# GNN message-passing layer followed by a routed expert feed-forward block

A Trainium2 kernel in raw Bass, and a series of changes to it. Each change is traced through the code, then its result is given.

The kernel gives each engine its own instruction stream and orders the streams with counted semaphores, several of which start with credit. The edge phase runs `n_pass` passes of `SB` steps; a step handles 625 edges in five lanes, one PSUM bank per lane: PE forms the edge product in `bank[j]`, DVE adds the gathered node rows, ACT applies Relu into `msg`, and PE folds `msg` with a one-hot matrix into `bank[6 + b]`. ACT copies that sum out, PE transposes it back into the same bank, and DVE adds it into `aggT`. The last 24 steps of a pass also multiply finished 250-column chunks of `aggT` by the first layer's weights, through the high and low halves in `part16`. Batch norms, the second layer, a residual, a second layernorm, gating and the experts follow.

## The inputs

The reference program's inputs, by name, type and shape:

~~~text
x: float32 [1250, 512]
src: int32 [21250]
dst: int32 [21250]
edge_attr_64: float32 [21250, 64]
L0_gnn_W_e: float32 [64, 512]
L0_gnn_b_e: float32 [512]
L0_gnn_W1: float32 [512, 1024]
L0_gnn_b1: float32 [1024]
L0_gnn_g1: float32 [1024]
L0_gnn_beta1: float32 [1024]
L0_gnn_W2: float32 [1024, 512]
L0_gnn_b2: float32 [512]
L0_gnn_g2: float32 [512]
L0_gnn_beta2: float32 [512]
L0_gnn_eps: float32 []
L0_ffn_gate_weight: float32 [512, 16]
L0_ffn_w1: float32 [16, 512, 512]
L0_ffn_b1: float32 [16, 512]
L0_ffn_w2: float32 [16, 512, 512]
L0_ffn_b2: float32 [16, 512]
~~~

## The kernel

This version passes the check below. Parts that the changes do not touch are left out, as marked.

~~~python
from contextlib import ExitStack
import concourse.bass as bass
from concourse import mybir
ALU = mybir.AluOpType
ACT = mybir.ActivationFunctionType
AX = mybir.AxisListType
F32 = mybir.dt.float32
F16 = mybir.dt.float16
I32 = mybir.dt.int32
U32 = mybir.dt.uint32
INPUTS = ["x", "src", "dst", "edge_attr_64", "L0_gnn_W_e", "L0_gnn_b_e", "L0_gnn_W1", "L0_gnn_b1", "L0_gnn_g1",
          "L0_gnn_beta1", "L0_gnn_W2", "L0_gnn_b2", "L0_gnn_g2", "L0_gnn_beta2", "L0_gnn_eps",
          "L0_ffn_gate_weight", "L0_ffn_w1", "L0_ffn_b1", "L0_ffn_w2", "L0_ffn_b2"]
def gnn_ffn_kernel(nc, x, src, dst, edge_attr, W_e, b_e, W1, b1, g1, beta1, W2, b2, g2, beta2, eps,
                   gate_w, fw1, fb1, fw2, fb2, out):
    N, H = x.shape
    E, ED = edge_attr.shape
    P = 125
    NT = N // P
    HK = H // 128
    J = 5
    SB = E // (P * J)
    XG = 2
    WIN = 64
    NWIN = -(-N // WIN)
    NPAD = N + WIN
    H2 = W1.shape[1]
    F1 = H2 // 128
    EX = gate_w.shape[1]
    K = N // EX * 2
    KH = K // 2
    LN_EPS = BN_EPS = 1e-5
    W_SCALE = 64.0
    CH = [(0, 375), (375, 375), (750, 500)]
    ZC = 250
    ZPARTS = 3
    ZSTEPS = 8
    ZHEAD = SB - ZPARTS * ZSTEPS
    YC = [(0, 250), (250, 375), (625, 625)]
    SOON = 5
    BITS = 30
    DIGIT = 3
    ROUNDS = 5
    LANES = 1 << DIGIT
    FAR = 1000.0
    A_SCALE = 1024.0
    E_SCALE = 8.0
    RING = 4
    CREDIT = RING * J
    XR = 4
    YR = 3
    RH = 6
# ... lines 53 to 59 left out
    SPRAY = ((0, 112), (112, P))
# ... lines 61 to 66 left out
    with ExitStack() as ctx:
        def sb(name, shape, dt):
            return ctx.enter_context(nc.sbuf_tensor(name, shape, dt))
        def sem(name):
            return ctx.enter_context(nc.semaphore(name))
        bank = [ctx.enter_context(nc.psum_tensor(f"bank{i}", [128, 512], F32)) for i in range(8)]
        node_rows = nc.dram_tensor("node_rows", (N, H), F32).ap()
        token_rows = nc.dram_tensor("token_rows", (N, H), F32).ap()
        def part(j):
            return j // 2
        def edges_landed(w, i):
            slot = i % SB % RING
            uses = SB // RING + (slot < SB % RING)
            return slot, w * (32 * uses) + (32 * uses + 32 if i >= SB else i // RING * 32 + 32)
        def rows_landed(w, i, j):
            n = 1 + (part(j) < 2)
            uses = SB // RING + (i % RING < SB % RING)
            return w * (16 * n * uses) + (i // RING + 1) * (16 * n)
# ... lines 85 to 95 left out
        def edge_take(parts, words):
            nonlocal edge_words
            edge_words += words
            return edge_home[0:parts, edge_words - words:edge_words]
# ... lines 100 to 129 left out
        ones16 = sb("ones16", [128, 128], F16)
        zeros = sb("zeros", [128, 256], F32)
        iota_win = sb("iota_win", [P, WIN], F32)
        iota_slot = sb("iota_slot", [P, K], F16)
        eps1 = sb("eps1", [128, 1], F32)
        idle = sb("idle", [128, 12], F32)
        stats = sb("stats", [P, NT, 6], F32)
        mean_var = sb("mean_var", [P, NT, 2], F32)
        rstd = sb("rstd", [P, NT], F32)
        shift_mean = sb("shift_mean", [P, NT], F32)
        std = sb("std", [P, NT], F32)
        vecA = sb("vecA", [3 * F1 + 3 * HK, 128], F32)
        vecB = sb("vecB", [2 * EX * HK, 128], F32)
        colA = sb("colA", [128, 3 * F1 + 3 * HK], F32)
        colB = sb("colB", [128, 2 * EX * HK], F32)
        st1 = sb("st1", [128, F1, 1 + ZPARTS, 6], F32)
        mv1 = sb("mv1", [128, F1, 2], F32)
        st2 = sb("st2", [128, HK, 3, 6], F32)
        mv2 = sb("mv2", [128, HK, 2], F32)
# ... lines 149 to 191 left out
        def row(r, j):
            return rows[:, r * J + j, :] if r < 2 else late_rows[r - 2][:, j, :]
# ... lines 194 to 196 left out
        def take(parts, words):
            nonlocal o
            o += words
            return big[0:parts, o - words:o]
# ... lines 201 to 220 left out
        def z1_of(f, n0, nn):
            return z1_parts[f][:, n0:n0 + nn] if n0 < ZPARTS * ZC else z1T[:, f, n0:n0 + nn]
        def h1_16(f, n0, nn):
            return z1T[:, f, n0:n0 + nn].bitcast(F16).rearrange("p (w n) -> p w n", w=2)
# ... lines 225 to 240 left out
        down16 = [pair16[1][:, b, :, :] for b in range(2)]
        xn2 = aggT[0:P, :, :].rearrange("p k n -> p (k n)")[:, 0:NT * H].rearrange("p (t h) -> p t h", t=NT)
        x16T = big[:, NT * H:NT * H + NT * HK * P].bitcast(F16).rearrange("p (t w k n) -> p t w k n", t=NT, w=2, n=P)
        affT = z2T[:, 0, :]
        at_least = z2T[:, 1, :]
        logitsT = rows_z2[0:2 * EX, 2 * N + NT * 128:3 * N + NT * 128]
        assert 3 * N + NT * 128 <= NT * H
        aff_lanes = rows_z2[0:P, 2 * N:2 * N + NT * 128].rearrange("p (t e l) -> p t e l", t=NT, e=EX)
        picked = bank[1][0:KH, 320:326]
        b1c, g1c, be1c = (colA[:, i * F1:(i + 1) * F1] for i in range(3))
        b2c, g2c, be2c = (colA[:, 3 * F1 + i * HK:3 * F1 + (i + 1) * HK] for i in range(3))
        x_in = [sem(f"x_in{g}") for g in range(NT // XG)]; dst_in = sem("dst_in"); src_in = sem("src_in"); params_in = sem("params_in"); vec_in = sem("vec_in")
        w1_in = sem("w1_in"); w2_in = sem("w2_in");
        iotas = sem("iotas"); consts = sem("consts")
        mv_ready = sem("mv_ready"); hot_clear = sem("hot_clear"); std_ready = sem("std_ready"); xn_ready = sem("xn_ready")
        be_hi = sem("be_hi"); norm_ready = sem("norm_ready"); tab_out = sem("tab_out")
        xt_ps = sem("xt_ps"); xt_sb = [sem(f"xt_sb{i}") for i in range(2)]; eps_ready = sem("eps_ready");
        ends_f_ready = sem("ends_f_ready"); ends_ps = sem("ends_ps"); src_i_ready = sem("src_i_ready"); base_ready = sem("base_ready"); pass_step = sem("pass_step"); base_ps = sem("base_ps")
        out_count = sem("out_count"); out_ps = sem("out_ps"); pass_ready = sem("pass_ready")
# ... lines 260 to 262 left out
        row_in = [[sem(f"row_in{r}{c}") for c in "abc"] for r in range(RING)]
        edge_hi = sem("edge_hi"); edge_lo = sem("edge_lo"); edge_tr = sem("edge_tr"); edge_cp = sem("edge_cp")
        edge_ps = sem("edge_ps"); row_used = sem("row_used"); msg_ready = sem("msg_ready"); folded = sem("folded")
        rel_ready = sem("rel_ready"); acc_done = sem("acc_done"); sum_out = sem("sum_out"); sum_turned = sem("sum_turned")
        pool_turn = sem("pool_turn"); agg_ready = sem("agg_ready")
        z1_ps = sem("z1_ps"); z1_sb = sem("z1_sb"); part_hi = sem("part_hi"); part_lo = sem("part_lo"); part_ps = sem("part_ps"); part_sb = sem("part_sb"); bn1_mv = sem("bn1_mv"); bn1_sd = sem("bn1_sd")
        bn1_ready = sem("bn1_ready"); h1_ready = sem("h1_ready")
        z2_ps = sem("z2_ps"); z2_sb = sem("z2_sb"); bn2_mv = sem("bn2_mv"); bn2_sd = sem("bn2_sd")
        bn2_ready = sem("bn2_ready"); y_ready = sem("y_ready"); y_ps = sem("y_ps"); x2_ready = sem("x2_ready")
        xn2_ready = sem("xn2_ready")
        rows_out = sem("rows_out"); x2_out = sem("x2_out"); xt2_ps = sem("xt2_ps"); xt2_hi = sem("xt2_hi"); xt2_sb = sem("xt2_sb"); logitT_ps = sem("logitT_ps"); logitT_sb = sem("logitT_sb")
        logit_ps = sem("logit_ps"); lsub_ready = sem("lsub_ready"); exp_ready = sem("exp_ready")
        search = sem("search"); aff_ready = sem("aff_ready"); affT_ps = sem("affT_ps"); affT_ready = sem("affT_ready")
        kept = sem("kept"); kth_ps = sem("kth_ps"); count_ps = sem("count_ps")
        above_ready = sem("above_ready"); above_ps = sem("above_ps"); taken_ready = sem("taken_ready")
        taken_ps = sem("taken_ps");
        pick_ready = sem("pick_ready"); pick_ps = sem("pick_ps"); idx_ready = sem("idx_ready")
        xg_in = [sem(f"xg_in{b}") for b in range(XR)]
        ew_in = [[sem(f"ew_in{b}{m}") for m in range(2)] for b in range(RH)]
# ... lines 282 to 291 left out
        def _(sp):
            for g in range(NT // XG):
                for r0, r1 in SPRAY:
                    sp.dma_start(xs[r0:r1, g * XG:(g + 1) * XG, :],
                                 x_t[r0:r1, g * XG:(g + 1) * XG, :]).then_inc(x_in[g], 16)
            def load_edges(i):
                for r0, r1 in SPRAY:
                    sp.dma_start(edge[i % RING][r0:r1].rearrange("p j c -> p (j c)"), ea_t[i, r0:r1, :]
                                 ).then_inc(edge_in[i % RING], 16)
            for half_rows in (slice(0, ED), slice(ED, 2 * ED)):
                sp.dma_start(We32[half_rows, :], W_e).then_inc(params_in, 16)
# ... lines 303 to 305 left out
            for g in range(NT // XG):
                sp.wait_ge(xn_ready, (g + 1) * XG)
                for r0, r1 in SPRAY:
                    sp.dma_start(by_tile(node_rows)[r0:r1, g * XG:(g + 1) * XG, :],
                                 xn[r0:r1, g * XG:(g + 1) * XG, :]).then_inc(tab_out, 16)
            load_edges(1)
            o = 0
# ... lines 313 to 318 left out
            for k in range(HK):
                sp.dma_start(W1_32[:, k, :], W1_t[:, k, :]).then_inc(w1_in, 16)
            sp.wait_ge(pass_ready, 1)
            n_pass = sp.value_load(n_pass_i[0:1, 0:1], min_val=1, max_val=2 + NWIN)
# ... lines 323 to 328 left out
            def load_expert(e, m):
                w = (fw1_t, fw2_t)[m]
                sp.dma_start(e_raw[e % RH][:, m, :].rearrange("p (k f) -> p k f", k=HK), w[e]
                             ).then_inc(ew_in[e % RH][m], 16)
            def reload(e):
                sp.wait_ge(h_ps, (e - RH) * HK + HK)
                load_expert(e, 0)
                sp.wait_ge(down_lo, (e - RH + 1) * HK)
                load_expert(e, 1)
# ... lines 338 to 424 left out
            def scatter_end(e):
                pool.wait_ge(y_out[e % 2], e // 2 * 32 + 32)
                pool.sem_inc(scattered, 1)
# ... lines 428 to 442 left out
        def _(act):
# ... lines 444 to 446 left out
            def load_table(func):
                act.activation(idle[:, loads[0]:loads[0] + 1], ones[:, 0:1], func)
                loads[0] += 1
# ... lines 450 to 452 left out
            def deviations(g):
                act.wait_ge(mv_ready, g + 1)
                act.activation(std[:, g * XG:(g + 1) * XG], mean_var[:, g * XG:(g + 1) * XG, 1], ACT.Sqrt,
                               bias=LN_EPS).then_inc(std_ready, 1)
            def normalise(g):
                act.wait_ge(norm_ready, g + 1)
                for t in range(g * XG, (g + 1) * XG):
                    act.activation(xn[:, t, :], xs[:, t, :], ACT.Identity, scale=rstd[:, t:t + 1],
                                   bias=shift_mean[:, t:t + 1]).then_inc(xn_ready, 1)
            deviations(0)
            for g in range(NT // XG):
# ... lines 464 to 466 left out
            act.wait_ge(params_in, 64)
            act.activation(be_high, be, ACT.Copy, scale=E_SCALE).then_inc(be_hi, 1)
            act.activation(We_hi[:], We32[:], ACT.Copy, scale=E_SCALE).then_inc(We_hi_ready, 1)
            act.wait_ge(edge_in[0], 32)
            act.activation(edge_hl[0][:, :, 0, :], edge[0], ACT.Copy).then_inc(edge_hi, 1)
            act.wait_ge(eps_ready, 1)
            for t in range(0, NT, 2):
                act.wait_ge(xt_ps, t + 1)
                act.activation(aggT[:, :, t * P:(t + 1) * P],
                               bank[t % 2][:, 0:HK * P].rearrange("p (k n) -> p k n", k=HK),
                               ACT.Copy, scale=eps1[:, 0:1]).then_inc(xt_sb[0], 1)
            def edge_columns(b):
                turned = bank[5][:].bitcast(F16)[:, 0:J * 128].rearrange("p (j c) -> p j c", j=J)
                act.activation(edge_T[b][:, :, 0:P], turned[:, :, 0:P], ACT.Copy)
                act.activation(edge_hi_T[b][0:ED, :, 0:P], turned[0:ED, :, 0:P], ACT.Copy).then_inc(edge_cp, 1)
            act.wait_ge(edge_tr, 2)
            edge_columns(0)
            act.wait_ge(edge_in[1], 32)
            act.activation(edge_hl[1][:, :, 0, :], edge[1], ACT.Copy).then_inc(edge_hi, 1)
            act.wait_ge(vec_in, 16 * 9)
            act.activation(gate16[:, :, 0, :], gate_s[:], ACT.Copy, scale=W_SCALE).then_inc(gate_hi, 1)
            act.wait_ge(pass_ready, 1)
            n_pass = act.value_load(n_pass_i[0:1, 0:1], min_val=1, max_val=2 + NWIN)
            def sum_copy(n, b):
                act.wait_ge(folded, n * J + 2 * J)
                act.wait_ge(sum_turned, n + 1)
                act.activation(fold_sum[:], bank[6 + b][:, 0:H // 2], ACT.Copy, scale=1.0 / E_SCALE).then_inc(sum_out, 1)
            def W1_high(k):
                act.activation(W1_16[:, 0, k, :], W1_32[:, k, :], ACT.Copy, scale=W_SCALE).then_inc(W1_hi, 1)
            def part_high(w, c):
                act.wait_ge(acc_done, w * SB + (c * ZSTEPS + ZHEAD))
                act.activation(part16[:, 0, :, :], aggT[:, :, c * ZC:(c + 1) * ZC], ACT.Copy).then_inc(part_hi, 1)
            def part_copy(w, q, b):
                c, f = divmod(q, F1)
                act.wait_ge(part_ps, w * (ZPARTS * F1) + (q + 1))
                act.activation(z1_parts[f][:, c * ZC:(c + 1) * ZC], bank[6 + b][:, H // 2:H // 2 + ZC], ACT.Identity,
                               scale=1.0 / W_SCALE, bias=b1c[:, f:f + 1]).then_inc(part_sb, 1)
            def step(w, i):
                n, b = w * SB + i, i % 2
                to, landed = edges_landed(w, i + 2)
                sum_copy(n, 1 - b)
                for j in range(J):
                    if j == 1 and i >= ZHEAD:
                        part_copy(w, i - ZHEAD, b)
                    if j == 3:
                        act.wait_ge(edge_tr, n + 3)
                        edge_columns(1 - b)
                    act.wait_ge(row_used, CREDIT + n * J + j + 1)
                    act.wait_ge(folded, n * J + j + 1)
                    act.activation(msg[:, b * J + j, :], bank[j][0:P, :], ACT.Relu).then_inc(msg_ready, 1)
                act.wait_ge(edge_in[to], landed)
                act.wait_ge(edge_tr, n + 2)
                act.activation(edge_hl[b][:, :, 0, :], edge[to], ACT.Copy).then_inc(edge_hi, 1)
                c, u = divmod(i + 1 - ZHEAD, ZSTEPS)
                if u == 0 and 0 <= c < ZPARTS:
                    part_high(w, c)
                if ZHEAD - 2 - HK <= i < ZHEAD - 2:
                    if i == ZHEAD - 2 - HK:
                        act.wait_ge(w1_in, 16 * HK)
                    W1_high(i - (ZHEAD - 2 - HK))
            act.wait_ge(vec_ps, 3)
            run_steps(act, n_pass, SB, step)
            sum_copy(n_pass * SB, 1)
            def add_bias_1(f):
                n0, nn = CH[2]
                act.wait_ge(z1_ps, f + 1)
                act.activation(z1T[:, f, n0:n0 + nn], bank[f][:, 0:nn], ACT.Identity,
                               scale=1.0 / W_SCALE, bias=b1c[:, f:f + 1]).then_inc(z1_sb, 1)
            def W2_high(f):
                act.activation(W2_16[:, 0, f, :], W2_raw[:, f * H:(f + 1) * H], ACT.Copy,
                               scale=W_SCALE).then_inc(W2_hi, 1)
            def bn1_deviations(i):
                f0, f1 = (0, SOON) if i == 0 else (SOON, F1)
                act.wait_ge(bn1_mv, i + 1)
                act.activation(bn_sd[:, 0, f0:f1], mv1[:, f0:f1, 1], ACT.Sqrt, bias=BN_EPS).then_inc(bn1_sd, 1)
            def silu_1(q):
                (n0, nn), f = CH[q // F1], q % F1
                act.wait_ge(bn1_ready, 1 if f < SOON else 2)
                if q >= 4:
                    act.wait_ge(h1_lo, q - 3)
                act.activation(silu[q % 4][:, 0:nn], z1_of(f, n0, nn), ACT.Silu,
                               scale=bn_sc[:, 0, f:f + 1], bias=bn_bi[:, 0, f:f + 1]).then_inc(h1_ready, 1)
            n0, nn = CH[2]
            act.wait_ge(agg_ready, 1)
            for k in range(HK):
                act.activation(h16[:, 0, k, :], aggT[:, k, n0:n0 + nn], ACT.Copy).then_inc(h_hi, 1)
            act.wait_ge(w2_in, 16 * F1)
            for f in range(3):
# ... lines 555 to 573 left out
            act.wait_ge(bn2_mv, 1)
            act.activation(bn_sd[:, 1, 0:HK], mv2[:, :, 1], ACT.Sqrt, bias=BN_EPS).then_inc(bn2_sd, 1)
            load_table(ACT.Silu)
            act.wait_ge(bn2_ready, 1)
            for n0, nn in YC:
                for f in range(HK):
                    act.activation(z2T[:, f, n0:n0 + nn], z2T[:, f, n0:n0 + nn], ACT.Silu,
                                   scale=bn_sc[:, 1, f:f + 1], bias=bn_bi[:, 1, f:f + 1]).then_inc(y_ready, 1)
            load_table(ACT.Sqrt)
            def deviations_2(g):
                act.wait_ge(mv_ready, NT // XG + g + 1)
                act.activation(std[:, g * NT // 2:(g + 1) * NT // 2],
                               mean_var[:, g * NT // 2:(g + 1) * NT // 2, 1], ACT.Sqrt,
                               bias=LN_EPS).then_inc(std_ready, 1)
            def logits_copy(c):
                cols = slice(c * 4 * P, min((c + 1) * 4, NT) * P)
                act.wait_ge(logitT_ps, c + 1)
                act.activation(logitsT[:, cols], bank[3 + c][0:2 * EX, 0:cols.stop - cols.start],
                               ACT.Copy).then_inc(logitT_sb, 1)
            deviations_2(0)
            for t in range(NT):
                act.wait_ge(xt2_ps, t + 1)
                act.activation(x16T[:, t, 0, :, :], bank[t % 3][:, 0:HK * P].rearrange("p (k n) -> p k n", k=HK),
                               ACT.Copy).then_inc(xt2_hi, 1)
                if t == 3:
                    deviations_2(1)
            for c in range(3):
                logits_copy(c)
            load_table(ACT.Exp)
            act.wait_ge(lsub_ready, 1)
            act.activation(lexp[:], lsub[:], ACT.Exp, scale=1.0 / W_SCALE).then_inc(exp_ready, 1)
            load_table(ACT.Gelu_apprx_tanh)
            act.wait_ge(affT_ps, 1)
            for c, n in ((1, 4), (2, 2)):
                act.activation(affT[:, c * 4 * P:(c * 4 + n) * P], bank[c][:, 0:n * P],
                               ACT.Copy).then_inc(affT_ready, 1)
            def columns(e):
                act.wait_ge(xT_ps, e * 2 + 2)
                act.activation(xT[e % 2][:, :, 0:KH], bank[0][:, 0:HK * KH].rearrange("p (k c) -> p k c", k=HK),
                               ACT.Copy).then_inc(xT_sb, 1)
            def gelu(e, half):
                act.wait_ge(h_ps, e * HK + half * 2 + 2)
                for f in (half * 2, half * 2 + 1):
                    act.activation(h32[e % 2][:, f, :], bank[2 + half][:, f % 2 * K:(f % 2 + 1) * K],
                                   ACT.Gelu_apprx_tanh,
                                   bias=colB[:, e * HK + f:e * HK + f + 1]).then_inc(gelu_ready, 1)
                act.wait_ge(gelu_ready, e * HK + half * 2 + 2)
                act.activation(hT[e % 2][:, 0, half * 2:half * 2 + 2, :], h32[e % 2][:, half * 2:half * 2 + 2, :],
                               ACT.Copy).then_inc(h_high, 1)
            def down_high(e):
                act.wait_ge(ew_in[e % RH][1], e // RH * 16 + 16)
                if e >= 2:
                    act.wait_ge(yT_ps, (e - 1) * HK)
                for c in range(HK):
                    cols = slice(c * H, (c + 1) * H)
                    act.activation(down16[e % 2][:, 0, cols], e_raw[e % RH][:, 1, cols], ACT.Copy,
                                   scale=W_SCALE).then_inc(down_hi, 1)
            def weigh(e):
                if e >= YR:
                    act.wait_ge(scattered, e - YR + 1)
                act.wait_ge(gat_ready, e + 1)
                act.wait_ge(yt_ps, e * 2 + 2)
                act.activation(yw[e % YR][:, 1, :], bank[7][0:KH, :], ACT.Copy,
                               scale=gat[:, e, 1:2]).then_inc(yw_ready[1], 1)
            def expert(e):
                gelu(e, 0)
# ... lines 640 to 656 left out
        def _(dve):
            steps = [0]
            def then(ins):
                steps[0] += 1
                ins.then_inc(dve_step, 1)
                dve.wait_ge(dve_step, steps[0])
            def layernorm_stats(source, ready, g, between=None):
                tiles = range(g * NT // 2, (g + 1) * NT // 2)
                for t in tiles:
                    if between:
                        between(t)
                    last = dve.bn_stats(stats[:, t, :], source[:, t, :])
                then(last)
                for t in tiles:
                    last = dve.bn_aggr(mean_var[:, t, :], stats[:, t, :])
                last.then_inc(ready, 1)
            def layernorm_rows(source, to, ready, g):
                t0, t1 = g * NT // 2, (g + 1) * NT // 2
                dve.wait_ge(std_ready, NT // XG + g + 1)
                then(dve.reciprocal(rstd[:, t0:t1], std[:, t0:t1]))
                for t in range(t0, t1):
                    dve.tensor_scalar(to[:, t, :], source[:, t, :], mean_var[:, t, 0:1], rstd[:, t:t + 1],
                                      ALU.subtract, ALU.mult).then_inc(ready, 1)
# ... lines 680 to 685 left out
            def by_lane(bk):
                return bk[0:P, 0:J * SB].rearrange("p (j s) -> p s j", j=J)
# ... lines 688 to 696 left out
            def norm_terms(g):
                cols = slice(g * XG, (g + 1) * XG)
                dve.wait_ge(std_ready, g + 1)
                then(dve.reciprocal(rstd[:, cols], std[:, cols]))
                dve.scalar_tensor_tensor(out=shift_mean[:, cols], in0=mean_var[:, cols, 0], scalar=-1.0,
                                         in1=rstd[:, cols], op0=ALU.mult, op1=ALU.mult).then_inc(norm_ready, 1)
# ... lines 703 to 766 left out
            def node_columns(t):
                dve.wait_ge(xt_ps, t + 1)
                dve.tensor_scalar(aggT[:, :, t * P:(t + 1) * P],
                                  bank[t % 2][:, 0:HK * P].rearrange("p (k n) -> p k n", k=HK),
                                  eps1[:, 0:1], None, ALU.mult).then_inc(xt_sb[1], 1)
            def edge_low(i):
                dve.wait_ge(edge_hi, i + 1)
                dve.tensor_tensor(edge_hl[i][:, :, 1, :], edge[i], edge_hl[i][:, :, 0, :],
                                  ALU.subtract).then_inc(edge_lo, 1)
# ... lines 776 to 785 left out
            edge_low(1)
            dve.tensor_scalar(before16[:], diff[:], 0.0, None, ALU.is_gt).then_inc(consts, 1)
            then(dve.tensor_scalar(lane_low[:], lane_diff[:], -float(LANES), None, ALU.is_gt))
            dve.scalar_tensor_tensor(out=lane_block[:], in0=lane_diff[:], scalar=0.0, in1=lane_low[:],
                                     op0=ALU.is_le, op1=ALU.mult).then_inc(consts, 1)
            then(dve.tensor_scalar(lane_bits[:], lane_bits[:], LANES - 1, BITS - DIGIT, ALU.bitwise_and,
                                   ALU.logical_shift_left))
# ... lines 793 to 796 left out
            dve.scalar_tensor_tensor(out=gate16[:, :, 1, :], in0=gate_s[:], scalar=W_SCALE,
                                     in1=gate16[:, :, 0, :], op0=ALU.mult, op1=ALU.subtract).then_inc(gate_lo, 1)
            dve.wait_ge(xt_sb[0], NT // 2)
            dve.wait_ge(zero_ps, 1)
            dve.wait_ge(pass_ready, 1)
            n_pass = dve.value_load(n_pass_i[0:1, 0:1], min_val=1, max_val=2 + NWIN)
            def accumulate(k, b):
                base = dve.value_load(base_i[0:1, bass.ds(k + 1, 1)], min_val=0, max_val=N - 1)
                window = aggT[:, :, bass.ds(base, WIN)]
                window = window.rearrange("p (a k) n -> p a k n", a=2)
                return dve.tensor_tensor(window, bank[6 + b][:, 0:HK * WIN]
                                         .rearrange("p (k a n) -> p a k n", k=HK // 2, a=2), window, ALU.add)
            def W1_low(w, k):
                dve.wait_ge(W1_hi, w * HK + (k + 1))
                dve.scalar_tensor_tensor(out=W1_16[:, 1, k, :], in0=W1_32[:, k, :], scalar=W_SCALE,
                                         in1=W1_16[:, 0, k, :], op0=ALU.mult, op1=ALU.subtract).then_inc(W1_lo, 1)
            def part_low(w, c):
                dve.wait_ge(part_hi, w * ZPARTS + (c + 1))
                dve.tensor_tensor(part16[:, 1, :, :], aggT[:, :, c * ZC:(c + 1) * ZC], part16[:, 0, :, :],
                                  ALU.subtract).then_inc(part_lo, 1)
            def part_statistics(w, q):
                c, f = divmod(q, F1)
                dve.wait_ge(part_sb, w * (ZPARTS * F1) + (q + 3))
                dve.bn_stats(st1[:, f, c, :], z1_parts[f][:, c * ZC:(c + 1) * ZC])
            def step(w, i):
                n, b = w * SB + i, i % 2
                dve.tensor_scalar(rel[b][:], dst_f[:, i, :], shift[:, bass.ds(n, 1)], None,
                                  ALU.subtract).then_inc(rel_ready, 1)
                dve.wait_ge(rel_ready, n + 1)
                dve.wait_ge(folded, n * J + J)
                dve.tensor_tensor(onehot[b][:], rel[b][:].unsqueeze(2).to_broadcast([P, J, WIN]),
                                  iota_win[:].unsqueeze(1).to_broadcast([P, J, WIN]),
                                  ALU.is_equal)
                dve.tensor_copy(dst_f[:, i, :], dst_left[:, i, :])
                for j in range(J):
                    dve.wait_ge(edge_ps, n * J + j + 1)
                    dve.wait_ge(row_in[i % RING][part(j)], rows_landed(w, i, j))
                    dve.scalar_tensor_tensor(out=bank[j][0:P, :], in0=row(i % RING, j), scalar=E_SCALE,
                                             in1=bank[j][0:P, :], op0=ALU.mult, op1=ALU.add).then_inc(row_used, 1)
                dve.wait_ge(sum_turned, n + 2)
                dve.wait_ge(acc_done, n + 1)
                accumulate(n, 1 - b).then_inc(acc_done, 1)
                if i >= ZHEAD:
                    part_statistics(w, i - ZHEAD)
                dve.wait_ge(edge_hi, n + 3)
                dve.tensor_tensor(edge_hl[b][:, :, 1, :], edge[edges_landed(w, i + 2)[0]],
                                  edge_hl[b][:, :, 0, :], ALU.subtract).then_inc(edge_lo, 1)
                c, u = divmod(i + 1 - ZHEAD, ZSTEPS)
                if u == 0 and 0 <= c < ZPARTS:
                    part_low(w, c)
                if ZHEAD - 2 - HK <= i < ZHEAD - 2:
                    W1_low(w, i - (ZHEAD - 2 - HK))
            run_steps(dve, n_pass, SB, step)
            dve.wait_ge(sum_turned, n_pass * SB + 2)
            dve.wait_ge(acc_done, n_pass * SB + 1)
            accumulate(n_pass * SB, 1).then_inc(agg_ready, 1)
            n0, nn = CH[2]
            dve.wait_ge(h_hi, HK)
            dve.tensor_tensor(h16[:, 1, :, :], aggT[:, :, n0:n0 + nn], h16[:, 0, :, :], ALU.subtract).then_inc(h_lo, 1)
            def W2_low(f):
                dve.wait_ge(W2_hi, f + 1)
                dve.scalar_tensor_tensor(out=W2_16[:, 1, f, :], in0=W2_raw[:, f * H:(f + 1) * H],
                                         scalar=W_SCALE, in1=W2_16[:, 0, f, :], op0=ALU.mult,
                                         op1=ALU.subtract).then_inc(W2_lo, 1)
            def z1_statistics(f):
                n0, nn = CH[2]
                dve.wait_ge(z1_sb, f + 1)
                then(dve.bn_stats(st1[:, f, ZPARTS, :], z1T[:, f, n0:n0 + nn]))
                last = dve.bn_aggr(mv1[:, f, :], st1[:, f, :, :].rearrange("p c s -> p (c s)"))
                if f in (SOON - 1, F1 - 1):
                    last.then_inc(bn1_mv, 1)
            def coefficients(i, k0, k, mv, g, beta, sd_sem, landed, ready):
                dve.wait_ge(sd_sem, landed)
                then(dve.reciprocal(bn_rs[:, i, k0:k], bn_sd[:, i, k0:k]))
                then(dve.tensor_tensor(bn_sc[:, i, k0:k], bn_rs[:, i, k0:k], g[:, k0:k], ALU.mult))
                then(dve.tensor_tensor(bn_ms[:, i, k0:k], bn_sc[:, i, k0:k], mv[:, k0:k, 0], ALU.mult))
                dve.tensor_tensor(bn_bi[:, i, k0:k], beta[:, k0:k], bn_ms[:, i, k0:k], ALU.subtract).then_inc(ready, 1)
# ... lines 874 to 882 left out
            def bias_2(c):
                n0, nn = CH[c]
                for d in range(HK):
                    q = c * HK + d
                    dve.wait_ge(z2_ps, q + 1)
                    dve.tensor_scalar(z2T[:, d, n0:n0 + nn], bank[q % 8][:, 0:nn], 1.0 / W_SCALE, b2c[:, d:d + 1],
                                      ALU.mult, ALU.add).then_inc(z2_sb, 1)
                    dve.wait_ge(z2_sb, q + 1)
                    last = dve.bn_stats(st2[:, d, c, :], z2T[:, d, n0:n0 + nn])
# ... lines 892 to 910 left out
            split_h1(1)
            bias_2(0)
            split_h1(2)
            bias_2(1)
            bias_2(2).then_inc(bn2_mv, 1)
            coefficients(1, 0, HK, mv2, g2c, be2c, bn2_sd, 1, bn2_ready)
            def add_x(t):
                dve.wait_ge(x_in[t // XG], 64)
                dve.wait_ge(y_ps, t + 1)
                dve.tensor_tensor(xs[:, t, :], xs[:, t, :], bank[t % 8][0:P, :], ALU.add).then_inc(x2_ready, 1)
            def add_ahead(t):
                add_x(t + 1)
                dve.wait_ge(x2_ready, t + 1)
            add_x(0)
            layernorm_stats(xs, mv_ready, 0, between=add_ahead)
            for t in range(NT // 2 + 1, NT):
                add_x(t)
            layernorm_rows(xs, xn2, xn2_ready, 0)
            def x16T_low(t):
                dve.wait_ge(xt2_hi, t + 1)
                dve.tensor_tensor(x16T[:, t, 1, :, :], bank[t % 3][:, 0:HK * P].rearrange("p (k n) -> p k n", k=HK),
                                  x16T[:, t, 0, :, :], ALU.subtract).then_inc(xt2_sb, 1)
            def first_lows(t):
                for i in {7: (0, 1), 9: (2,)}.get(t, ()):
                    x16T_low(i)
            dve.wait_ge(x2_ready, NT)
            layernorm_stats(xs, mv_ready, 1, between=first_lows)
            x16T_low(3)
            layernorm_rows(xs, xn2, xn2_ready, 1)
            for t in range(4, NT):
                x16T_low(t)
            dve.wait_ge(logit_ps, 1)
            parts = bank[7][0:P, 0:NT * 2 * EX].rearrange("p (t w e) -> p t w e", t=NT, w=2)
            then(dve.tensor_copy(logits[:], parts[:, :, 1, :]))
            then(dve.tensor_tensor(logits[:], parts[:, :, 0, :], logits[:], ALU.add))
            then(dve.tensor_reduce(lmax[:], logits[:], AX.X, ALU.max))
            dve.tensor_tensor(lsub[:], logits[:], lmax[:].unsqueeze(2).to_broadcast([P, NT, EX]),
                              ALU.subtract).then_inc(lsub_ready, 1)
# ... lines 949 to 962 left out
            with dve.Fori(0, BITS // DIGIT // ROUNDS) as turn:
              for u in range(ROUNDS):
# ... lines 965 to 969 left out
                dve.wait_ge(search, i * 6 + 2)
                dve.tensor_scalar(keep[:], reached[:], float(K), None, ALU.is_ge).then_inc(kept, 1)
                dve.tensor_scalar(lane_bits[:], lane_bits[:], DIGIT, None,
                                  ALU.logical_shift_right).then_inc(search, 1)
                dve.wait_ge(count_ps, i + 1)
                dve.tensor_scalar(digit[:], bank[3][:, 0:1], -1.0, None, ALU.add).then_inc(search, 1)
                dve.wait_ge(search, i * 6 + 4)
                dve.scalar_tensor_tensor(out=kth_bits[:], in0=digit[:], scalar=place[:, 0:1], in1=kth_bits[:],
                                         op0=ALU.logical_shift_left, op1=ALU.bitwise_or).then_inc(search, 1)
                dve.tensor_scalar(place[:], place[:], -float(DIGIT), None, ALU.add).then_inc(search, 1)
                dve.wait_ge(search, i * 6 + 6)
            dve.wait_ge(kth_ps, 1)
            then(dve.tensor_copy(kth[:], bank[3][0:P, 128:256].rearrange("p (e l) -> p e l", l=LANES)[:, :, 0]))
            def per_token(v):
                return v.unsqueeze(1).to_broadcast([P, NT, EX])
# ... lines 985 to 997 left out
            def choose(e):
                if e >= 2:
                    dve.wait_ge(pick_ps, e - 1)
                for t in range(NT):
                    last = dve.tensor_scalar(pick[e % 2][:, t, :], iota_slot[:], slot[:, e, t:t + 1],
                                             None, ALU.is_equal)
                last.then_inc(pick_ready, 1)
# ... lines 1005 to 1012 left out
            def columns(e):
                dve.wait_ge(xT_ps, e * 2 + 1)
                dve.tensor_copy(xT[e % 2][:, :, KH:K], bank[1][:, 0:HK * KH].rearrange("p (k c) -> p k c", k=HK)
                                ).then_inc(xT_sb, 1)
            def weigh(e):
                if e >= YR:
                    dve.wait_ge(scattered, e - YR + 1)
                dve.wait_ge(gat_ready, e + 1)
                dve.wait_ge(yt_ps, e * 2 + 1)
                dve.tensor_scalar(yw[e % YR][:, 0, :], bank[6][0:KH, :], gat[:, e, 0:1], None,
                                  ALU.mult).then_inc(yw_ready[0], 1)
            def low_h(e, half):
                b, f = e % 2, slice(half * 2, half * 2 + 2)
                dve.wait_ge(h_high, e * 2 + half + 1)
                dve.tensor_tensor(hT[b][:, 1, f, :], h32[b][:, f, :], hT[b][:, 0, f, :],
                                  ALU.subtract).then_inc(h_low, 1)
# ... lines 1029 to 1061 left out
        def _(pe):
# ... lines 1063 to 1085 left out
            def edge_transposes(m, b):
                pe.wait_ge(edge_lo, m + 2)
                for j in range(J):
                    last = pe.transpose(bank[5][:].bitcast(F16)[:, j * 128:j * 128 + P],
                                        edge_hl[b][:, j, :, :].rearrange("p a c -> p (a c)"),
                                        ident16[0:P, 0:P])
                last.then_inc(edge_tr, 1)
            edge_transposes(0, 0)
            for t in range(2, NT):
# ... lines 1095 to 1104 left out
            n_pass = pe.value_load(n_pass_i[0:1, 0:1], min_val=1, max_val=2 + NWIN)
            def fold(j, b):
                for a in range(2):
                    last = pe.matmul(bank[6 + b][a * WIN:(a + 1) * WIN, 0:H // 2], onehot[b][:, j, :],
                                     msg[:, b * J + j, a * (H // 2):(a + 1) * (H // 2)],
                                     start=(j == 0), stop=(j == J - 1), skip_group_check=True)
                last.then_inc(folded, 1)
            def turn_sum(n, b):
                pe.wait_ge(sum_out, n + 1)
                for k in range(HK // 2):
                    last = pe.transpose(bank[6 + b][:, k * 128:(k + 1) * 128], fold_sum[:, k * 128:(k + 1) * 128],
                                        ident[:])
                last.then_inc(sum_turned, 1)
            def edge_product(j, b):
                pe.matmul(bank[j][0:P, :], edge_T[b][:, j, 0:P], We_hi[:], start=True, stop=False,
                          skip_group_check=True)
                pe.matmul(bank[j][0:P, :], edge_hi_T[b][:, j, 0:P], We_lo[0:ED + 2, :], start=False, stop=True,
                          skip_group_check=True).then_inc(edge_ps, 1)
            def product(bk, n, weights, values, begin=True, end=True):
                for p, (i, j) in enumerate(((0, 0), (0, 1), (1, 0))):
                    for k in range(n):
                        last = pe.matmul(bk, weights(i, k), values(j, k), start=(begin and p == k == 0),
                                         stop=(end and p == 2 and k == n - 1), skip_group_check=True)
                return last
            def part_product(w, q, b):
                c, f = divmod(q, F1)
                if f == 0:
                    pe.wait_ge(W1_lo, w * HK + HK)
                    pe.wait_ge(part_lo, w * ZPARTS + (c + 1))
                pe.wait_ge(part_sb, w * (ZPARTS * F1) + (q + 1))
                product(bank[6 + b][:, H // 2:H // 2 + ZC], HK, lambda i, k: W1_16[:, i, k, f * 128:(f + 1) * 128],
                        lambda j, k: part16[:, j, k, :]).then_inc(part_ps, 1)
            def step(w, i):
                n, b = w * SB + i, i % 2
                pe.wait_ge(msg_ready, n * J + J)
                fold(3, 1 - b)
                fold(4, 1 - b)
                edge_transposes(n + 1, 1 - b)
                pe.wait_ge(acc_done, n + 1)
                if i >= ZHEAD:
                    part_product(w, i - ZHEAD, b)
                for j in range(2, J):
                    edge_product(j, b)
                turn_sum(n, 1 - b)
                pe.wait_ge(msg_ready, n * J + J + 3)
                for j in range(3):
                    fold(j, b)
                pe.wait_ge(edge_cp, n + 2)
                for j in range(2):
                    edge_product(j, 1 - b)
            pe.wait_ge(edge_cp, 1)
            for j in range(2):
                edge_product(j, 0)
            run_steps(pe, n_pass, SB, step)
            pe.wait_ge(msg_ready, n_pass * (SB * J) + J)
            fold(3, 1)
            fold(4, 1)
            turn_sum(n_pass * SB, 1)
            assert F1 == 8
            n0, nn = CH[2]
            for k in range(HK):
                pe.wait_ge(h_hi, k + 1)
# ... lines 1167 to 1194 left out
            for t in range(NT):
                c = [i for i, (n0, nn) in enumerate(YC) if n0 < (t + 1) * P][-1]
                pe.wait_ge(y_ready, (c + 1) * HK)
                if t >= 8:
                    pe.wait_ge(x2_ready, t - 7)
                for k in range(HK):
                    last = pe.transpose(bank[t % 8][0:P, k * 128:(k + 1) * 128], z2T[:, k, t * P:(t + 1) * P],
# ... lines 1202 to 1234 left out
            def tally(mask, dst_bank):
                return pe.matmul(dst_bank[0:P, 0:NT * EX], ones16[0:P, 0:P],
                                 mask[:].rearrange("p t e -> p (t e)"), start=True, stop=True)
# ... lines 1238 to 1330 left out
def run_steps(eng, n_pass, steps, step):
    with eng.Fori(0, n_pass) as w:
        for i in range(steps):
            step(w, i)
def kernel(**inputs):
# ... lines 1336 to 1340 left out
    for name in INPUTS:
# ... lines 1342 to 1345 left out
        args.append(nc.dram_tensor(f"in_{name}", a.shape, mybir.dt.from_np(a.dtype), kind="ExternalInput").ap())
    out = nc.dram_tensor("out_0", inputs["x"].shape, F32, kind="ExternalOutput").ap()
# ... lines 1348 to 1351 left out
~~~

## The check

Each version is built for the chip and then run in the instruction-level simulator with its race detector on. The run must end, and the outputs must be finite and agree with the reference within bounds. A version can fail by a data race (a PSUM bank conflict among them), a semaphore race, a deadlock, NaN or inf, wrong values, a read of memory that it has not written, or a refusal by the build. The simulator fills memory that was never written with NaN and refuses most reads of bytes that still belong to an earlier tile.

## Change 1, to the kernel above

~~~diff
--- before.py
+++ after.py
@@ -504,26 +504,28 @@
             def step(w, i):
                 n, b = w * SB + i, i % 2
                 to, landed = edges_landed(w, i + 2)
-                sum_copy(n, 1 - b)
                 for j in range(J):
-                    if j == 1 and i >= ZHEAD:
-                        part_copy(w, i - ZHEAD, b)
-                    if j == 3:
+                    if j == 1:
+                        if i >= ZHEAD:
+                            part_copy(w, i - ZHEAD, b)
+                        sum_copy(n, 1 - b)
+                    if j == 2:
                         act.wait_ge(edge_tr, n + 3)
                         edge_columns(1 - b)
+                        c, u = divmod(i + 1 - ZHEAD, ZSTEPS)
+                        if u == 0 and 0 <= c < ZPARTS:
+                            part_high(w, c)
+                    if j == 3:
+                        act.wait_ge(edge_in[to], landed)
+                        act.wait_ge(edge_tr, n + 2)
+                        act.activation(edge_hl[b][:, :, 0, :], edge[to], ACT.Copy).then_inc(edge_hi, 1)
+                    if j == 4 and ZHEAD - 2 - HK <= i < ZHEAD - 2:
+                        if i == ZHEAD - 2 - HK:
+                            act.wait_ge(w1_in, 16 * HK)
+                        W1_high(i - (ZHEAD - 2 - HK))
                     act.wait_ge(row_used, CREDIT + n * J + j + 1)
                     act.wait_ge(folded, n * J + j + 1)
                     act.activation(msg[:, b * J + j, :], bank[j][0:P, :], ACT.Relu).then_inc(msg_ready, 1)
-                act.wait_ge(edge_in[to], landed)
-                act.wait_ge(edge_tr, n + 2)
-                act.activation(edge_hl[b][:, :, 0, :], edge[to], ACT.Copy).then_inc(edge_hi, 1)
-                c, u = divmod(i + 1 - ZHEAD, ZSTEPS)
-                if u == 0 and 0 <= c < ZPARTS:
-                    part_high(w, c)
-                if ZHEAD - 2 - HK <= i < ZHEAD - 2:
-                    if i == ZHEAD - 2 - HK:
-                        act.wait_ge(w1_in, 16 * HK)
-                    W1_high(i - (ZHEAD - 2 - HK))
             act.wait_ge(vec_ps, 3)
             run_steps(act, n_pass, SB, step)
             sum_copy(n_pass * SB, 1)
@@ -829,6 +831,9 @@
                                   ALU.is_equal)
                 dve.tensor_copy(dst_f[:, i, :], dst_left[:, i, :])
                 for j in range(J):
+                    c, u = divmod(i + 1 - ZHEAD, ZSTEPS)
+                    if j == 4 and u == 0 and 0 <= c < ZPARTS:
+                        part_low(w, c)
                     dve.wait_ge(edge_ps, n * J + j + 1)
                     dve.wait_ge(row_in[i % RING][part(j)], rows_landed(w, i, j))
                     dve.scalar_tensor_tensor(out=bank[j][0:P, :], in0=row(i % RING, j), scalar=E_SCALE,
@@ -836,14 +841,11 @@
                 dve.wait_ge(sum_turned, n + 2)
                 dve.wait_ge(acc_done, n + 1)
                 accumulate(n, 1 - b).then_inc(acc_done, 1)
-                if i >= ZHEAD:
-                    part_statistics(w, i - ZHEAD)
                 dve.wait_ge(edge_hi, n + 3)
                 dve.tensor_tensor(edge_hl[b][:, :, 1, :], edge[edges_landed(w, i + 2)[0]],
                                   edge_hl[b][:, :, 0, :], ALU.subtract).then_inc(edge_lo, 1)
-                c, u = divmod(i + 1 - ZHEAD, ZSTEPS)
-                if u == 0 and 0 <= c < ZPARTS:
-                    part_low(w, c)
+                if i >= ZHEAD:
+                    part_statistics(w, i - ZHEAD)
                 if ZHEAD - 2 - HK <= i < ZHEAD - 2:
                     W1_low(w, i - (ZHEAD - 2 - HK))
             run_steps(dve, n_pass, SB, step)
@@ -1136,25 +1138,25 @@
                         lambda j, k: part16[:, j, k, :]).then_inc(part_ps, 1)
             def step(w, i):
                 n, b = w * SB + i, i % 2
+                pe.wait_ge(edge_cp, n + 1)
+                edge_product(0, b)
+                edge_product(1, b)
                 pe.wait_ge(msg_ready, n * J + J)
                 fold(3, 1 - b)
                 fold(4, 1 - b)
-                edge_transposes(n + 1, 1 - b)
                 pe.wait_ge(acc_done, n + 1)
                 if i >= ZHEAD:
                     part_product(w, i - ZHEAD, b)
-                for j in range(2, J):
-                    edge_product(j, b)
+                edge_product(2, b)
+                edge_product(3, b)
+                edge_transposes(n + 1, 1 - b)
+                pe.wait_ge(msg_ready, n * J + J + 2)
+                fold(0, b)
+                fold(1, b)
                 turn_sum(n, 1 - b)
+                edge_product(4, b)
                 pe.wait_ge(msg_ready, n * J + J + 3)
-                for j in range(3):
-                    fold(j, b)
-                pe.wait_ge(edge_cp, n + 2)
-                for j in range(2):
-                    edge_product(j, 1 - b)
-            pe.wait_ge(edge_cp, 1)
-            for j in range(2):
-                edge_product(j, 0)
+                fold(2, b)
             run_steps(pe, n_pass, SB, step)
             pe.wait_ge(msg_ready, n_pass * (SB * J) + J)
             fold(3, 1)
~~~

The change reorders one edge step on ACT, DVE and PE, and moves the first two `edge_product` calls to the top of the step that uses them. Two things are to be checked: whether `part_high` writes `part16` only after the previous chunk's last `part_product` has read it, and whether `bank[0]` and `bank[1]` are rewritten only after the previous step's Relu reads of them.

`part_high(w, c)` runs where `i + 1 - ZHEAD` is 8c, so for c = 1 or 2 it shares a step with product q = 8c - 1, the last of the previous chunk. ACT issues it at `j == 2`. At `j == 1` of that step, `part_copy` has waited for `part_ps` at `w * (ZPARTS * F1) + (q + 1)`, raised by that product's last matmul. Matmuls complete in program order, as the Trainium skill's TensorE page states, so `part16` has been read. `part_low` awaits `part_hi` and comes later still. For c = 0 of a later pass, step `SB - 1` already awaited the last product.

`msg_ready` runs J ahead, since PE asks for J in step 0; Relu j of step n makes it `n * J + J + j + 1`. Before `fold(2, b)` PE waits for `n * J + J + 3`, so Relu 0, 1 and 2 are done before the next step's first two products. Each Relu waited for `row_used`, so DVE's adds are done too. In step 0 the products follow `edge_cp` 1, like the removed prologue. Products 0 to 4 run once in order, so `edge_ps` keeps its meaning.

Verdict: it passes the check.

Result: the version passed the check.

## Change 2, on top of change 1

~~~diff
--- before.py
+++ after.py
@@ -1141,6 +1141,8 @@
                 pe.wait_ge(edge_cp, n + 1)
                 edge_product(0, b)
                 edge_product(1, b)
+                if i >= ZHEAD:
+                    part_product(w, i - ZHEAD, b)
                 pe.wait_ge(msg_ready, n * J + J)
                 fold(3, 1 - b)
                 fold(4, 1 - b)
~~~

The change adds a guarded `part_product(w, i - ZHEAD, b)` after the first two edge products and keeps the later call in the same step. Two things are to be checked: whether the `part_ps` count that `part_copy` awaits still marks the last write of its product, and whether the upper half of `bank[6 + b]` stays unwritten while `part_copy` reads it.

From step `ZHEAD` on, `part_ps` rises twice per step. `part_copy` with q = 0 waits for `w * (ZPARTS * F1) + 1`, which the added call supplies, while the later call still has to write the same columns. The count no longer marks the last write. The later call's `part_sb, ... (q + 1)` does not cover this step's `part_copy` either, so the upper half can be written while it is read. Both faults need the added call to have finished.

An earlier one lies in the bank's lower half. In step n - 1, `accumulate` reads `bank[6 + 1 - b]`, which is this step's `bank[6 + b]`, columns 0 to 255, and raises `acc_done` to n + 1. PE waits for that value only further down. Before the added call's first matmul it waits for `edge_cp`, `W1_lo`, `part_lo` and `part_sb`. In step `ZHEAD`, `part_lo` comes from `part_low` at `j == 4` of step n - 1, ahead of `accumulate` in DVE's program.

So the first matmul writes `bank[6 + b]` unordered against DVE's read. Disjoint columns do not help, since the hardware does not arbitrate within a bank.

Verdict: it fails with a data race.

Result: the version failed with a data race.

~~~text
PsumBankConflict: PSUM bank conflict (core 0): PE WRITE(bank6) and the earlier DVE READ(bank6) both use PSUM bank 6, partitions 0-31, and nothing orders them: the earlier instruction is DVE instruction #180 and engine PE is only synchronized with DVE instructions through #178. Two engines may not access one 2048-byte PSUM bank within the same 32-partition quadrant at the same time, reads included and whether or not their bytes overlap (here partitions 0-127 on DVE and 0-127 on PE): the bank is one single-ported RAM per partition and the hardware does not arbitrate. On trn2 the NEFF runs to completion and NRT reports TRAINIUM_NC_ERROR_TYPE_PSUM_COLLISION (NRT_EXEC_COMPLETED_WITH_ERR, code 1004), a colliding read can return corrupted data and a colliding Activation or DVE write is mostly dropped; measured for every pairing of a PE write, an Activation read or write and a DVE read or write in one block, clean across quadrants and across banks. Order the two with a semaphore wait, or put them on different banks. (neuron-cc's scheduler fences such pairs, in a pass concourse does not run; Tile serializes the accesses to each PSUM bank.)
[cut]
~~~

## Change 3, on top of change 1

~~~diff
--- before.py
+++ after.py
@@ -841,6 +841,8 @@
                 dve.wait_ge(sum_turned, n + 2)
                 dve.wait_ge(acc_done, n + 1)
                 accumulate(n, 1 - b).then_inc(acc_done, 1)
+                if i >= ZHEAD:
+                    part_statistics(w, i - ZHEAD)
                 dve.wait_ge(edge_hi, n + 3)
                 dve.tensor_tensor(edge_hl[b][:, :, 1, :], edge[edges_landed(w, i + 2)[0]],
                                   edge_hl[b][:, :, 0, :], ALU.subtract).then_inc(edge_lo, 1)
~~~

The change adds a guarded `part_statistics(w, i - ZHEAD)` right after `accumulate` on DVE and keeps the later call in the same step. Two things are to be checked: whether the two writes of the same `st1` slot are ordered and leave the same values, and whether `part_copy` can raise `part_sb` to the awaited count without anything DVE does after the earlier call.

Both calls in a step have the same q, hence the same f and c, and both run `dve.bn_stats(st1[:, f, c, :], ...)` with no increment. Between them stand the wait `edge_hi, n + 3`, the `edge_hl` subtraction and the wait on `part_sb`. ACT raises `edge_hi` at `j == 3`, after Relu 2, which waited for DVE's add of j = 2; it raises `part_sb` earlier, at `j == 1`. Neither wait covers DVE work past that add, so neither covers the first `bn_stats`.

The Trainium skill's VectorE page says the drain after an operation is not a data-visibility fence, so the two writes of one `st1` slot are unordered and the race detector refuses them. Both read the same unchanged `z1_parts` columns, so a chip would hold the same six values in either order; only the check's rule is broken.

`accumulate` in this step waits for `sum_turned, n + 2`. PE's `turn_sum` follows `msg_ready` at `n * J + J + 2`, that is Relu 1, which ACT issues after `part_copy`. The awaited `part_sb` needs nothing DVE does later, so no circle forms.

Verdict: it fails with a data race.

Result: the version failed with a data race.

~~~text
RaceCondition: Single-core race (core 0)
WRITE(st1) without proper synchronization with prior op WRITE(st1) which is DVE instruction #191, but this WRITE is only synchronized with DVE instructions through #187.
Prior Instruction I-4887 : DVE BNStats wait:S[part_sb]>=R[DVE_tmp_4884] out=[dt.float32@st1_set:[[192, 128], [1, 6]]] in=[dt.float32@xs_home_set:[[5120, 128], [1, 250]]] 
Current Instruction I-4893 : DVE BNStats wait:S[part_sb]>=R[DVE_tmp_4884] out=[dt.float32@st1_set:[[192, 128], [1, 6]]] in=[dt.float32@xs_home_set:[[5120, 128], [1, 250]]] 
~~~
